# A change to a kernel

A Trainium2 kernel in raw Bass. Each change is traced through the code before it is run; then its result is given, and at the end why.

## The inputs

From the reference program:

~~~python
kernel_name = 'mk_sandwich_d1_jaxref_r8_67650f'
_drawn_inputs = setup_inputs
def setup_inputs(seed: int=0):
    np.random.seed(seed)
    _w = jnp.asarray
    def _L0_attn_setup():
        import jax, jax.numpy as jnp
        import numpy as np
        B, T, C = (4, 512, 256)
        key = jax.random.key(seed)
        k0, k1, k2, k3 = jax.random.split(key, 4)
        s = 0.02
        x = jax.random.normal(k0, (B, T, C), jnp.float32)
        W_act = jax.random.normal(k1, (C, 2 * C), jnp.float32) * s
        W_val = jax.random.normal(k2, (C, C), jnp.float32) * s
        W_rec = jax.random.normal(k3, (C, 2 * C), jnp.float32) * s
        return {'x': x, 'W_act': W_act, 'W_val': W_val, 'W_rec': W_rec}
    _L0_attn_in = _L0_attn_setup()
    def _L0_ffn_setup():
        import jax, jax.numpy as jnp
        import numpy as np
        B, S, H = (2, 64, 256)
        E, I, K = (64, 176, 6)
        NS = 2
        SH_I = I * NS
        key = jax.random.key(seed)
        ks = jax.random.split(key, 6)
        s = 0.02
        return {'hidden_states': jax.random.normal(ks[0], (B, S, H), jnp.float32), 'gate_w': jax.random.normal(ks[1], (E, H), jnp.float32) * s, 'experts_w1': jax.random.normal(ks[2], (E, I, H), jnp.float32) * s, 'experts_w2': jax.random.normal(ks[3], (E, H, I), jnp.float32) * s, 'shared_gate_up': jax.random.normal(ks[4], (2 * SH_I, H), jnp.float32) * s, 'shared_down': jax.random.normal(ks[5], (H, SH_I), jnp.float32) * s}
    _L0_ffn_in = _L0_ffn_setup()
    _d = {'L0_attn_x': _L0_attn_in['x'], 'L0_attn_W_act': _L0_attn_in['W_act'], 'L0_attn_W_val': _L0_attn_in['W_val'], 'L0_attn_W_rec': _L0_attn_in['W_rec'], 'L0_ffn_gate_w': _L0_ffn_in['gate_w'], 'L0_ffn_experts_w1': _L0_ffn_in['experts_w1'], 'L0_ffn_experts_w2': _L0_ffn_in['experts_w2'], 'L0_ffn_shared_gate_up': _L0_ffn_in['shared_gate_up'], 'L0_ffn_shared_down': _L0_ffn_in['shared_down']}
    _x0 = _d['L0_attn_x']
    _d['L0_attn_x'] = jax.random.normal(jax.random.fold_in(jax.random.key(seed), 1), (2, 512, 256), dtype=_x0.dtype)
    del _x0
    return _d
def setup_inputs(seed=0):
    import zlib
    import numpy as np
    out = dict(_drawn_inputs(seed))
    spreads = {}
    factors = {}
    for name, (base, spread) in spreads.items():
        noise = np.random.default_rng([zlib.crc32(name.encode()), seed]).standard_normal(out[name].shape)
        drawn = base * np.exp(spread * noise) if base else spread * noise
        out[name] = jnp.asarray(drawn.astype(out[name].dtype))
    for name, factor in factors.items():
        out[name] = (out[name] * factor).astype(out[name].dtype)
    return out
~~~

## The kernel

This version passes the check below. Parts that the changes do not touch are left out, as marked.

~~~python
from contextlib import ExitStack
import concourse.bass as bass
from concourse import mybir
F32 = mybir.dt.float32
BF16 = mybir.dt.bfloat16
I32 = mybir.dt.int32
U32 = mybir.dt.uint32
U16 = mybir.dt.uint16
ALU = mybir.AluOpType
ACT = mybir.ActivationFunctionType
AX = mybir.AxisListType
P = 128
EPS = 1e-5
TOPK = 6
EXTRA = 2
RING = 8
SPAN = 1024
def moe_block(nc, x, w_act, w_rec, w_val, gate, pairs, w12, w2b, sgu, sd_a, sd_b, out):
    NTOK, C = x.shape
    NT = NTOK // P
    B = 2
    T = NTOK // B
    TB = T // P
    KC = C // P
    E = gate.shape[2]
    I = (w12.shape[2] - C) // KC
    IR = I - P
    HALF = 64
    PK = 2 * P + HALF + IR
    PW2 = KC * PK
    PW = pairs.shape[2]
    IS = sgu.shape[2] // 2
# ... lines 33 to 39 stand in the diff
    assert NT == 8 and KC == 2 and B == 2 and E % 2 == 0 and 0 < IR <= HALF and len(SC) == 3
    assert NTOK <= SPAN and PW == PW2 + 3 * C
    x_slots = nc.dram_tensor("x_slots", [E * SPAN + 2 * EXTRA * P, W], F32).ap()
    y_rows = nc.dram_tensor("y_rows", [YTRASH + (8 + EXTRA) * P, C], F32).ap()
    with ExitStack() as ctx:
        def sb(name, shape, dt=F32):
            return ctx.enter_context(nc.sbuf_tensor(name, shape, dt))
        def sem(name):
            return ctx.enter_context(nc.semaphore(name))
        bank = [ctx.enter_context(nc.psum_tensor(f"bank{i}", [P, 512], F32)) for i in range(8)]
        ident = sb("ident", [P, P])
        tri = sb("tri", [P, P], BF16)
        ones = sb("ones", [P, P], BF16)
        expert8 = sb("expert8", [P, TB, E], BF16)
# ... lines 54 to 66 left out
        x_sb = sb("x_sb", [P, NT, C])
        work = sb("work", [P, NT, C])
        work2 = sb("work2", [P, NT, C])
        early = sb("early", [P, 8 * W])
# ... lines 71 to 91 stand in the diff
        prob, cw = (r4_flat[:, NT * E * n:NT * E * (n + 1)].rearrange("p (c e) -> p c e", c=NT) for n in range(2))
        xz = r4_flat[:, 2 * NT * E:2 * NT * E + EXTRA * W].rearrange("p (n w) -> p n w", n=EXTRA)
        x2nT = sb("x2nT", [P, KC, NTOK])
        stats = sb("stats", [P, NT, 6])
# ... lines 96 to 100 left out
        nt0 = sb("nt0", [P, NT])
# ... lines 102 to 107 left out
        topk = sb("topk", [P, NT, 8])
# ... lines 109 to 111 left out
        wk = sb("wk", [P, NT, TOPK])
# ... lines 113 to 115 left out
        upto = sb("upto", [P, E])
        before = sb("before", [P, E])
        ext_no = sb("ext_no", [P, EXTRA, E])
        ext_e = sb("ext_e", [P, EXTRA, E])
        ext_a, ext_b, ext_m, ext_h = (attw[:, at:at + EXTRA * E].rearrange("p (n e) -> p n e", n=EXTRA)
                                      for at in range(12 * P, 16 * P, EXTRA * E))
        ext_s = sb("ext_s", [P, 3, EXTRA])
        ext_i = sb("ext_i", [P, 2 * EXTRA + 1], I32)
        ext_v = sb("ext_v", [P, EXTRA])
        ext_r = sb("ext_r", [P, EXTRA], U32)
        spare_no = sb("spare_no", [P, EXTRA])
# ... lines 127 to 134 left out
        lg_b, rank_b, count_b = bank[4], bank[5], bank[7]
        x_b, h_b, y_b = (bank[5], bank[7]), bank[0:2], (bank[2], bank[3], bank[4], bank[6])
# ... lines 137 to 148 left out
        norm_act = sem("norm_act")
# ... lines 150 to 181 left out
        count_ps = sem("count_ps")
        count_read = sem("count_read")
# ... lines 184 to 187 left out
        sent_first = [[sem(f"sent_first{u}_{p}") for p in range(3)] for u in range(2)]
        sent = [[sem(f"sent{k}_{p}") for p in range(2)] for k in range(TOPK)]
        token_done = sem("token_done")
# ... lines 191 to 195 left out
        dn_cp = sem("dn_cp")
        xg_in = [sem(f"xg_in{j}") for j in range(8)]
        w_ld = [sem(f"w_ld{j}") for j in range(2 * RING)]
        w_ext = [sem(f"w_ext{n}") for n in range(EXTRA)]
        ext_fill = sem("ext_fill")
        xz_in = [sem(f"xz_in{n}") for n in range(EXTRA)]
        tx_ps = sem("tx_ps")
        xT_done = sem("xT_done")
        h_ps = sem("h_ps")
        h_done = sem("h_done")
# ... lines 206 to 218 stand in the diff
        o_h = sem("o_h")
        o_y_ps = sem("o_y_ps")
        o_y = sem("o_y")
        def scattered(s):
            return 16 * (s // 8 + 1)
        UNIT = (range(0, TB), range(TB, TB + 2), range(TB + 2, NT))
        def is_extra(s):
# ... lines 226 to 231 stand in the diff
            return 16 * (1 + (q >= 2 * RING))
        QUADS = (2, 26)
        LATE = 4
        EXTRA_AT = 18
        in_loop = (*range(RING, RING + LATE), *range(2 * RING, E // 2))
        assert LATE * PW >= 5 * B * T
        UP = (1, 2, 4, 8)
        assert T % (2 * UP[-1]) == 0
        def parts(scratch, n):
            return tuple(scratch[:, k, 0:2 * n].rearrange("p (m n) -> p m n", m=2) for k in range(2))
        def factors(b, first, end, dist, scratch):
            n = (end - 1 - first) // (2 * dist) + 1
            return (Z[:, :, b, first:end:2 * dist], Z[:, :, b, first - dist:end - dist:2 * dist],
                    parts(scratch, n))
        CUT = 13 * T // 16
        def in_work(c):
            return work[:, c, :]
        def in_x(c):
            return x_sb[:, c, :]
        def in_sum(c):
            return sum_b[c // 2][:, C * (c % 2):C * (c % 2) + C]
        def in_row(c):
            return rows[:, c, 0:C]
        block = ctx.enter_context(nc.Block())
        @block.sync
        def _(sp):
            xt = x.rearrange("(c p) d -> p c d", p=P)
            for k in range(4):
                sp.dma_start(x_sb[:, 2 * k:2 * k + 2, :], xt[:, 2 * k:2 * k + 2, :]).then_inc(x_in[k], 16)
# ... lines 261 to 268 left out
            slots = x_slots[0:E * SPAN].rearrange("(e r) w -> r e w", r=SPAN)[0:P]
            sp.dma_start(x_slots[E * SPAN:E * SPAN + EXTRA * P].rearrange("(n r) w -> r n w", r=P), empty_rows[:, 0:EXTRA, :]
# ... lines 271 to 273 left out
            yr = y_rows[0:YTRASH].rearrange("(k p c) d -> p k c d", k=TOPK, c=NT)
            def load_pair(q):
                sp.dma_start(w_all[:, home(q), :], pairs[q]).then_inc(w_ld[home(q)], 16)
            def load_rows(s):
                sp.dma_start(xg[:, s % 8, :], x_slots[SPAN * s:SPAN * s + P, :]).then_inc(xg_in[s % 8], 16)
            for q in (*range(RING), *range(RING + LATE, 2 * RING)):
                load_pair(q)
            for p in range(3):
                sp.wait_ge(sent_first[0][p], 16 * TOPK * TB // 3)
                sp.wait_ge(sent_first[1][p], 16 * TOPK * 2 // 3)
            for s in range(8):
                if s < TOPK:
                    for p in range(2):
                        sp.wait_ge(sent[TOPK - 1 - s][p], 16)
                load_rows(s)
            def extra_rows(n):
                sp.wait_ge(ext_fill, 16 * EXTRA)
                r = sp.value_load(ext_i[0:1, EXTRA + n:EXTRA + n + 1], min_val=0, max_val=E * SPAN + (EXTRA - 1) * P)
                sp.dma_start(xz[:, n, :], x_slots[bass.ds(r, P), :]).then_inc(xz_in[n], 16)
            def extra_expert(n):
                return sp.value_load(ext_i[0:1, n:n + 1], min_val=0, max_val=E - 1)
            def extra_first(n, e):
                by_k = w12[bass.ds(e, 1)].rearrange("e p n -> p (e n)")[:, 0:KC * I].rearrange("p (k i) -> p k i", k=KC)
# ... lines 297 to 299 left out
            def extra_second(n, e):
                one = w12[bass.ds(e, 1)].rearrange("e p n -> p (e n)")
                sp.dma_start(wx[:, PW2 + C * n:PW2 + C * n + C], one[:, KC * I:KC * I + C]).then_inc(w_ext[n], 16)
# ... lines 303 to 309 stand in the diff
                        extra_rows(n)
                    elif s == EXTRA_AT + 8 * n + 2:
                        e = extra_expert(n)
# ... lines 313 to 315 left out
                n = 2 * ((s - LATE) // 5) + ((s - LATE) % 5 == 2)
                if s >= LATE and (s - LATE) % 5 in (0, 2) and n < len(in_loop):
                    q = in_loop[n]
# ... lines 319 to 324 stand in the diff
                    sp.wait_ge(scat[s % 8], scattered(s))
                for k in range(TOPK):
                    sp.dma_start(yr[:, k], zeros[:].unsqueeze(1).to_broadcast([P, NT, C])).then_inc(y_zero, 16)
                sp.wait_ge(y_zero, 16 * TOPK)
                with sp.Fori(0, E) as e:
# ... lines 330 to 347 stand in the diff
        def _(pool):
            pool.memset(ident[:], 0.0).then_inc(consts, 1)
            pool.wait_ge(consts, 1)
            pool.affine_select(out=ident[:], in_=ident[:], compare_op=ALU.not_equal, fill=1.0, base=0,
# ... lines 352 to 355 left out
            pool.memset(ones[:], 1.0).then_inc(consts, 1)
            pool.wait_ge(consts, 6)
            pool.affine_select(out=tri[:], in_=ones[:], compare_op=ALU.is_gt, fill=0.0, base=0,
# ... lines 359 to 366 left out
            pool.iota(spare_no[:], [[P, EXTRA]], base=E * SPAN, channel_multiplier=0,
                      allow_small_or_imprecise_dtypes=True).then_inc(consts, 1)
            pool.iota(turn_no[:, 0:TB], [[TOPK * NTOK + 1, TB]], base=TOPK * NTOK, channel_multiplier=NT,
                      allow_small_or_imprecise_dtypes=True).then_inc(consts, 1)
            pool.iota(turn_no[:, TB:NT], [[2, 2], [TOPK * NTOK + 1, 2]], base=TOPK * NTOK + TB, channel_multiplier=NT,
                      allow_small_or_imprecise_dtypes=True).then_inc(consts, 1)
            pool.memset(below[:, :, E:E + 2], 2e38).then_inc(consts, 1)
            pool.iota(expert8[:], [[0, TB], [SPAN // P, E]], base=0, channel_multiplier=0,
                      allow_small_or_imprecise_dtypes=True).then_inc(consts, 1)
            pool.iota(ext_no[:], [[1, EXTRA], [0, E]], base=0, channel_multiplier=0,
                      allow_small_or_imprecise_dtypes=True).then_inc(consts, 1)
            pool.iota(ext_e[:], [[0, EXTRA], [1, E]], base=0, channel_multiplier=0,
                      allow_small_or_imprecise_dtypes=True).then_inc(consts, 1)
            steps = [0]
            def mark(ins):
                steps[0] += 1
                ins.then_inc(pool_chain, 1)
            def link(ins):
                mark(ins)
                pool.wait_ge(pool_chain, steps[0])
            def scale(b, t0):
# ... lines 388 to 395 left out
                link(pool.tensor_tensor(Z[:, :, b, t0:], Z[:, :, b, t0:],
                                        inv[:, b:b + 1, t0:].to_broadcast([P, 2, T - t0]), ALU.mult))
            def level(b, first, dist):
                hi, lo, (pr, pi) = factors(b, first, T, dist, prod_pool)
                n = hi.shape[2]
                mark(pool.tensor_tensor(pr, lo[:, 0:1].to_broadcast([P, 2, n]), hi, ALU.mult))
                link(pool.tensor_tensor(pi, lo[:, 1:2].to_broadcast([P, 2, n]), hi[:, ::-1], ALU.mult))
                mark(pool.tensor_tensor(hi[:, 0], pr[:, 0], pi[:, 0], ALU.subtract))
# ... lines 404 to 410 left out
            def send(u):
                pool.wait_ge(slot_done, u + 1)
                wide = len(UNIT[u])
                for n in range(TOPK * wide):
                    k, c = TOPK - 1 - n // wide, UNIT[u][n % wide]
                    if n >= 3 and u < 2:
                        pool.wait_ge(sent_first[u][n % 3], 16 * (n // 3))
                    if n >= 3 and u == 2:
                        pool.wait_ge(sent[TOPK - 1 - (n - 3) // 2][(n - 3) % 2], 16)
                    pool.indirect_dma_start(x_slots, bass.IndirectOffsetOnAxis(
                        ap=slot_i[:, c, k:k + 1], axis=0), rows[:, c, :], None
# ... lines 422 to 426 left out
            for s in range(NB):
                if s == 4:
# ... lines 429 to 431 left out
                    pool.iota(xz[:, :, C:W].bitcast(U16), [[P, EXTRA], [0, E]], base=YTRASH + 8 * P, channel_multiplier=1
                              ).then_inc(pos_done, 1)
                    pool.wait_ge(pos_done, 2)
                    for n in range(EXTRA):
                        pool.indirect_dma_start(x_slots, bass.IndirectOffsetOnAxis(
                            ap=ext_r[:, n:n + 1], axis=0), xz[:, n, :], None).then_inc(ext_fill, 16)
                pool.wait_ge(y_done, s + 1)
# ... lines 439 to 444 stand in the diff
                act.wait_ge(var_done, q + 1)
                act.activation(rs0[:, c0:c0 + n], ve[:, c0:c0 + n], ACT.Abs_reciprocal_sqrt).then_inc(rs_act, 1)
            def normalise(q, dst, src, c0, first=2, n=TB):
                act.wait_ge(rstd_done, q + 1)
                act.wait_ge(shift_done, q + 1)
                for c in range(c0 + first, c0 + n):
                    act.activation(dst(c), src(c), ACT.Identity, bias=shift[:, c:c + 1],
                                   scale=rstd[:, c:c + 1]).then_inc(norm_act, 1)
# ... lines 453 to 474 left out
            def gate_silu(n):
                rows = SC[n % 3][1]
# ... lines 477 to 479 left out
                act.activation(gsil[0:rows, n % 2, :], bank[2 * (n % 2)][0:rows, :], ACT.Silu).then_inc(gu_sil, 1)
            def copy_down(k):
                act.wait_ge(dn_ps, k + 1)
                act.activation(work[:, 2 * k:2 * k + 2, :], dn_b[k][:].rearrange("p (c d) -> p c d", c=2),
                               ACT.Copy).then_inc(dn_cp, 1)
            def turned(u):
                first, n, w = UNIT[u][0], len(UNIT[u]), P * (UNIT[u][0] % TB)
# ... lines 487 to 492 left out
            for k in range(KC):
                act.wait_ge(xnT_ps, k + 1)
                act.activation(xnT[:, k, 0, 1:T + 1], bank[k][:], ACT.Copy).then_inc(xnT_act, 1)
# ... lines 496 to 500 left out
            act.activation(xnT[:, 1, 1, 1:T + 1], bank[3][:], ACT.Copy).then_inc(xnT_act, 1)
# ... lines 502 to 533 left out
            for t in range(NP):
# ... lines 535 to 542 left out
                for s in (2 * t, 2 * t + 1):
                    if E // 2 <= s < E // 2 + LOW * NT:
                        c, k = divmod(s - E // 2, LOW)
                        act.wait_ge(wk_done, 1)
                        act.activation(diag[:, c, k, :], ident[:], ACT.Copy, scale=wk[:, c, k:k + 1]).then_inc(diag_done, 1)
            act.wait_ge(ext_done, 1)
            with act.If(act.value_load(ext_i[0:1, 2 * EXTRA:2 * EXTRA + 1], min_val=0, max_val=1)):
                act.wait_ge(y_ps, NP)
                with act.Fori(0, E * NT) as n:
                    act.wait_ge(o_h_ps, n + 1)
                    act.activation(hT[:, 0, 0:P], h_b[0][:, 0:P], ACT.Silu).then_inc(o_h, 1)
                    act.activation(hT_r[0:IR, 0, :], h_b[0][0:IR, P:2 * P], ACT.Silu).then_inc(o_h, 1)
# ... lines 555 to 558 left out
        def _(pe):
            WARM = 30
            def turn(b, src, dst):
                for k in range(KC):
                    for j in range(TB):
                        mm = pe.transpose(dst[k][:, P * j:P * j + P], src(TB * b + j)[:, P * k:P * k + P], ident[:])
                    yield mm
            def turn_unit(u):
                first, b = UNIT[u][0], UNIT[u][0] // TB
                for k in range(KC):
                    for c in UNIT[u]:
                        mm = pe.transpose(x2T_b[b][k][:, P * (c % TB):P * (c % TB) + P], in_row(c)[:, P * k:P * k + P],
                                          ident[:])
                    mm.then_inc(x2T_ps, 1)
            def product_z(b):
                for m in range(2):
                    for k in range(2 * KC):
                        late = k // KC
                        mm = pe.matmul(bank[4 + 2 * b + m][:], wact_sb[:, k, m, :], xnT[:, k % KC, b, late:late + T],
                                       start=(k == 0), stop=(k == 2 * KC - 1))
                    mm.then_inc(z_ps, 1)
            def product_r(c):
                b, j = c // TB, c % TB
                for k in range(2 * KC):
                    at = P * j + k // KC
                    mm = pe.matmul(bank[c // 2][:, C * (c % 2):C * (c % 2) + C], xnT[:, k % KC, b, at:at + P],
                                   wrec_sb[:, k, :], start=(k == 0), stop=(k == 2 * KC - 1))
                if c % 2:
                    mm.then_inc(r_ps, 1)
            def product_v(k):
                for c in (2 * k, 2 * k + 1):
                    b = c // TB
                    for m in range(2):
                        mm = pe.matmul(bank[4 + c // 2][:, C * (c % 2):C * (c % 2) + C],
                                       Z[:, m, b, P * (c % TB):P * (c % TB) + P], wval_sb[:, m, :],
                                       start=(m == 0), stop=(m == 1))
                mm.then_inc(v_ps, 1)
            def logits(u):
                for c in UNIT[u]:
                    for k in range(KC):
                        mm = pe.matmul(bank[4][:, E * c:E * c + E], x2nT[:, k, P * c:P * c + P], gate_sb[:, k, :],
                                       start=(k == 0), stop=(k == KC - 1))
                mm.then_inc(lg_ps, 1)
            def down(k):
                for c in (2 * k, 2 * k + 1):
                    for j, (_, rows) in enumerate(SC):
                        w = sda_sb[:, j, :] if j < 2 else sdb_sb[:]
                        mm = pe.matmul(dn_b[k][:, C * (c % 2):C * (c % 2) + C],
                                       hidT[0:rows, j, P * c:P * c + P], w, start=(j == 0), stop=(j == 2))
                mm.then_inc(dn_ps, 1)
            def gate_up(n, gs=(0, 1)):
                half, (at, rows) = n // 3, SC[n % 3]
# ... lines 611 to 614 left out
                for g in gs:
                    for k in range(KC):
                        mm = pe.matmul(bank[2 * (n % 2) + g][0:rows, :], sgu_sb[:, k, IS * g + at:IS * g + at + rows],
                                       x2nT[:, k, T * half:T * half + T], start=(k == 0), stop=(k == KC - 1))
                if g == 1:
                    mm.then_inc(gu_ps, 1)
            def rank(u):
# ... lines 622 to 625 left out
                for t in range(1, z):
                    c0 = max(a, t)
                    pe.matmul(rank_b[:, E * c0:E * z], ones[:], mask[:, c0 - t:z - t, :].rearrange("p c e -> p (c e)"),
                              start=False, stop=False)
                pe.matmul(rank_b[:, E * a:E * z], ones[:], expert8[:, 0:z - a, :].rearrange("p c e -> p (c e)"),
                          start=False, stop=True).then_inc(rank_ps, 1)
            def counts():
# ... lines 633 to 639 stand in the diff
            pe.wait_ge(consts, 8)
            for _ in range(WARM):
                pe.transpose(bank[7][:, 0:P], ident[:], ident[:])
            pe.wait_ge(norm_dve, 2)
            pe.wait_ge(norm_act, 2)
            for mm in turn(0, in_work, bank[0:2]):
                mm.then_inc(xnT_ps, 1)
# ... lines 647 to 650 left out
            pe.wait_ge(norm_act, 4)
            for mm in turn(1, in_work, bank[2:4]):
                mm.then_inc(xnT_ps, 1)
# ... lines 654 to 669 left out
            pe.wait_ge(norm_act, 8)
# ... lines 671 to 691 left out
            pe.wait_ge(norm_act, 10)
# ... lines 693 to 698 left out
            pe.wait_ge(norm_act, 12)
# ... lines 700 to 718 left out
            pe.wait_ge(dn_cp, 1)
            down(2)
            pe.wait_ge(dn_cp, 2)
# ... lines 722 to 738 left out
            def rest(t):
                w = weights(2 * t)
                for k in range(KC):
                    for i in range(2):
                        r, n = HALF * i, (HALF, IR)[i]
                        at = PK * k + 2 * P + r
                        mm = pe.matmul(h_b[t % 2][r:r + n, 2 * P:3 * P], w[:, at:at + n],
                                       xT[:, t % 4, i, k, :], start=(k == 0), stop=(k == KC - 1))
                mm.then_inc(h_ps, 1)
            def output(*ts):
# ... lines 749 to 756 left out
                for t in ts:
                    for i in range(2):
                        mm = pe.matmul(y_b[2 * (t % 2) + i][:, 0:C], hT[:, t % 4, P * i:P * i + P],
                                       weights(2 * t)[:, PW2 + C * i:PW2 + C * i + C], start=False, stop=True)
                    mm.then_inc(y_ps, 1)
            def turn_rows(t):
                if t >= 2:
                    pe.wait_ge(xT_done, t - 1)
                for i in range(2):
                    s = 2 * t + i
                    if is_extra(s):
                        pe.wait_ge(xz_in[s - X0], 16)
                    else:
                        pe.wait_ge(xg_in[expert(s) % 8], 16 * (expert(s) // 8 + 1))
                    src = xz[:, s - X0, :] if is_extra(s) else xg[:, expert(s) % 8, :]
                    for k in range(KC):
                        at = C * i + P * k
                        mm = pe.transpose(x_b[t % 2][:, at:at + P], src[:, P * k:P * k + P], ident[:])
                mm.then_inc(tx_ps, 1)
            pe.wait_ge(rank_read, 3)
            pe.wait_ge(count_read, 1)
            pe.wait_ge(dn_cp, 4)
# ... lines 779 to 797 left out
            for t in range(QUADS[1], NP):
                if t > QUADS[1] and t + 1 < NP:
# ... lines 800 to 802 left out
                if t == QUADS[1]:
                    output(t - 2, t - 1)
                else:
# ... lines 806 to 812 stand in the diff
                pe.matmul(h_b[0][:], ident[:], x2nT[:, 0, 0:T], start=True, stop=True)
            pe.wait_ge(ext_done, 1)
            with pe.If(pe.value_load(ext_i[0:1, 2 * EXTRA:2 * EXTRA + 1], min_val=0, max_val=1)):
                with pe.Fori(0, E) as e:
                    pe.wait_ge(o_ld, 32 * e + 32)
                    for c in range(NT):
                        for k in range(KC):
                            pe.matmul(h_b[0][:, 0:P], ow12[:, I * k:I * k + P], x2nT[:, k, P * c:P * c + P],
                                      start=(k == 0), stop=(k == KC - 1))
                        for k in range(KC):
                            mm = pe.matmul(h_b[0][0:IR, P:2 * P], ow12[:, I * k + P:I * k + I],
                                           x2nT[:, k, P * c:P * c + P], start=(k == 0), stop=(k == KC - 1))
                        mm.then_inc(o_h_ps, 1)
                        pe.wait_ge(o_h, 2 * NT * e + 2 * c + 2)
                        pe.wait_ge(o_y, NT * e + c + 1)
                        pe.matmul(y_b[0][:, 0:C], hT[:, 0, 0:P], ow12[:, KC * I:KC * I + C], start=True, stop=False)
                        pe.matmul(y_b[0][:, 0:C], hT_r[0:IR, 0, :], ow2b, start=False, stop=True).then_inc(o_y_ps, 1)
# ... lines 830 to 850 stand in the diff
            count = [0]
            def mark(ins):
                count[0] += 1
                ins.then_inc(d, 1)
            def settle():
                dve.wait_ge(d, count[0])
            def link(ins):
                mark(ins)
                settle()
            def stats_of(src, cs):
                for c in cs:
                    mark(dve.bn_stats(stats[:, c, :], src(c)))
                settle()
                for c in cs:
                    mark(dve.bn_aggr(mv[:, c, :], stats[:, c, :]))
            def variances(c0, n=TB):
                settle()
                cs = slice(c0, c0 + n)
                dve.tensor_scalar(ve[:, cs], mv[:, cs, 1], EPS, None, ALU.add).then_inc(var_done, 1)
            def sharpen(q, c0, n=TB):
                cs = slice(c0, c0 + n)
                dve.wait_ge(rs_act, q + 1)
                link(dve.scalar_tensor_tensor(nt0[:, cs], rs0[:, cs], -0.5, rs0[:, cs], ALU.mult, ALU.mult))
                link(dve.tensor_tensor(nt1[:, cs], nt0[:, cs], ve[:, cs], ALU.mult))
                dve.scalar_tensor_tensor(rstd[:, cs], nt1[:, cs], 1.5, rs0[:, cs], ALU.add, ALU.mult
                                         ).then_inc(rstd_done, 1)
                dve.wait_ge(rstd_done, q + 1)
                dve.scalar_tensor_tensor(shift[:, cs], mv[:, cs, 0], -1.0, rstd[:, cs], ALU.mult, ALU.mult
# ... lines 879 to 883 left out
            for b in range(B):
# ... lines 885 to 887 left out
                variances(TB * b)
                sharpen(b, TB * b)
                normalise(b, in_work, in_x, TB * b)
            dve.wait_ge(xnT_ps, 3)
            dve.tensor_copy(xnT[:, 0, 1, 1:T + 1], bank[2][:]).then_inc(xnT_dve, 1)
# ... lines 893 to 911 left out
            def gate_up(n):
                half, rows = n // 3, SC[n % 3][1]
                dve.wait_ge(gu_sil, n + 1)
                dve.tensor_tensor(hidT[0:rows, n % 3, T * half:T * half + T], gsil[0:rows, n % 2, :],
                                  bank[2 * (n % 2) + 1][0:rows, :], ALU.mult).then_inc(gu_mul, 1)
# ... lines 917 to 940 left out
            def added(k):
                cs = slice(2 * k, 2 * k + 2)
                dve.wait_ge(norm_dve, 5 + 2 * k)
                dve.wait_ge(norm_act, 5 + 2 * k)
                link(dve.tensor_tensor(x_sb[:, cs, :], x_sb[:, cs, :], work[:, cs, :], ALU.add))
                stats_of(in_x, (2 * k, 2 * k + 1))
            def columns(u):
                first, n, w = UNIT[u][0], len(UNIT[u]), P * (UNIT[u][0] % TB)
                dve.wait_ge(x2T_ps, 2 * u + 1)
                dve.tensor_copy(x2nT[:, 0, P * first:P * (first + n)], x2T_b[first // TB][0][:, w:w + P * n]
# ... lines 951 to 953 left out
            def choose(h):
                cs = UNIT[h]
                at = slice(cs[0], cs[-1] + 1)
# ... lines 957 to 960 left out
                for c in cs:
                    mark(dve.max(top8[:, c, :], below[:, c, :]))
                settle()
                for c in cs:
                    mark(dve.match_replace(left[:, c, :], top8[:, c, :], below[:, c, :], 3e38))
                settle()
                dve.tensor_scalar(mask[:, at, :], left[:, at, 0:E], 2.5e38, None, ALU.is_gt).then_inc(mask_done, 1)
                dve.wait_ge(mask_done, h + 1)
                link(dve.tensor_tensor_scan(prob[:, at, :].rearrange("p c e -> p (c e)"),
                                            mask[:, at, :].rearrange("p c e -> p (c e)"), zeros[:, 0:E * len(cs)],
                                            0.0, ALU.add, ALU.add))
                mark(dve.scalar_tensor_tensor(rows[:, at, C:W].bitcast(U16), prob[:, at, :], -float(NTOK),
                                              turn_no[:, at].unsqueeze(2).to_broadcast([P, len(cs), E]), ALU.mult, ALU.add))
            def place(h):
                cs = UNIT[h]
                at = slice(cs[0], cs[-1] + 1)
# ... lines 977 to 980 left out
                dve.wait_ge(rank_read, h + 1)
                for c in cs:
                    mark(dve.max(topk[:, c, :], key[:, c, :]))
# ... lines 984 to 989 stand in the diff
                if n == 0:
                    dve.wait_ge(lg_exp, 1)
                    link(dve.tensor_tensor(cw, prob, mask[:], ALU.mult))
                elif n == 1:
                    link(dve.tensor_reduce(wsum[:], cw, AX.X, ALU.add))
                elif n == 2:
                    link(dve.reciprocal(wnorm[:], wsum[:]))
                elif n == 3:
                    link(dve.tensor_tensor(cw, cw, wnorm[:].unsqueeze(2).to_broadcast(every), ALU.mult))
                elif n % 3 == 1:
                    link(dve.tensor_tensor(prob, key[:], topk[:, :, k:k + 1].to_broadcast(every), ALU.is_equal))
                elif n % 3 == 2:
                    link(dve.tensor_tensor(prob, prob, cw, ALU.mult))
                elif k < TOPK - 1:
                    link(dve.tensor_reduce(wk[:, :, k], prob, AX.X, ALU.add))
                else:
                    dve.tensor_reduce(wk[:, :, k], prob, AX.X, ALU.add).then_inc(wk_done, 1)
            shape = [P, EXTRA, E]
            before_b, upto_b = before[:].unsqueeze(1).to_broadcast(shape), upto[:].unsqueeze(1).to_broadcast(shape)
            count_all = total[:].unsqueeze(1).to_broadcast(shape)
            def count_blocks():
                dve.wait_ge(count_ps, 1)
                dve.tensor_copy(total[:], count_b[:, 0:E]).then_inc(count_read, 1)
                dve.wait_ge(count_read, 1)
                link(dve.tensor_scalar(full_i[:], total[:], float(P - 1), None, ALU.add))
                link(dve.tensor_scalar(full_i[:], full_i[:], 7, None, ALU.arith_shift_right))
# ... lines 1016 to 1021 stand in the diff
                link(dve.scalar_tensor_tensor(ext_m, ext_no[:], 1.0, before_b, ALU.add, ALU.subtract))
                link(dve.tensor_tensor(ext_a, ext_a, ext_b, ALU.mult))
                link(dve.tensor_tensor(ext_b, ext_a, ext_e[:], ALU.mult))
                link(dve.tensor_reduce(ext_s[:, 0, :], ext_b, AX.X, ALU.add))
                mark(dve.tensor_tensor(ext_h, ext_e[:], ext_s[:, 0, :].unsqueeze(2).to_broadcast(shape), ALU.is_equal))
                link(dve.scalar_tensor_tensor(ext_b, ext_e[:], float(SPAN // P), ext_m, ALU.mult, ALU.add))
                link(dve.scalar_tensor_tensor(ext_b, ext_b, -float(E * SPAN // P), ext_no[:], ALU.add, ALU.subtract))
                link(dve.tensor_tensor(ext_b, ext_a, ext_b, ALU.mult))
                link(dve.tensor_reduce(ext_s[:, 1, :], ext_b, AX.X, ALU.add))
                link(dve.scalar_tensor_tensor(ext_b, ext_m, -float(P), count_all, ALU.mult, ALU.add))
                link(dve.tensor_tensor(ext_b, ext_a, ext_b, ALU.mult))
                link(dve.tensor_reduce(ext_s[:, 2, :], ext_b, AX.X, ALU.add))
                mark(dve.tensor_copy(ext_i[:, 0:EXTRA], ext_s[:, 0, :]))
                link(dve.scalar_tensor_tensor(ext_s[:, 1, :], ext_s[:, 1, :], float(P), spare_no[:], ALU.mult, ALU.add))
                mark(dve.tensor_copy(ext_i[:, EXTRA:2 * EXTRA], ext_s[:, 1, :]))
                link(dve.tensor_scalar(ext_v[:], ext_s[:, 2, :], row_no[:, 0:1], None, ALU.is_le))
                link(dve.scalar_tensor_tensor(ext_s[:, 1, :], ext_s[:, 1, :], -float(EXTRA * P), spare_no[:],
                                              ALU.add, ALU.subtract))
# ... lines 1040 to 1046 stand in the diff
            running_max(0)
            dve.tensor_scalar(Z[:, :, 0, CUT:], Z[:, :, 0, CUT:], 1.0, None, ALU.add).then_inc(z_plus, 1)
            dve.wait_ge(inv_act, 1)
            dve.wait_ge(pk, 1)
# ... lines 1051 to 1054 left out
            for m in range(2):
                mark(dve.scalar_tensor_tensor(Z[:, m, 0, 0:CUT], Z[:, m, 0, 0:CUT], 1.0, v, ALU.add, ALU.mult))
            settle()
# ... lines 1058 to 1061 left out
            for dist in UP[::-1]:
                level(0, 3 * dist - 1, T, dist)
            dve.tensor_copy(nt0[:, 0:1], nt0[:, 0:1]).then_inc(kv_done, 1)
# ... lines 1065 to 1074 left out
            mark(dve.scalar_tensor_tensor(Z[:, 0, 1, :], Z[:, 0, 1, :], 1.0, v, ALU.add, ALU.mult))
            choose(0)
            mark(dve.scalar_tensor_tensor(Z[:, 1, 1, :], Z[:, 1, 1, :], 1.0, v, ALU.add, ALU.mult))
            settle()
            place(0)
            for dist in UP:
                level(1, 2 * dist - 1, T, dist)
            scan_blocks(1)
            dve.tensor_copy(nt0[:, 0:1], nt0[:, 0:1]).then_inc(scan_mid, 1)
            level(1, 3 * UP[-1] - 1, T, UP[-1])
            for dist in UP[-2::-1]:
                level(1, 3 * dist - 1, T, dist)
            dve.tensor_copy(nt0[:, 0:1], nt0[:, 0:1]).then_inc(kv_done, 1)
# ... lines 1088 to 1109 left out
            normalise(7, in_row, in_x, 6, 1)
            choose(1)
            columns(2)
            place(1)
# ... lines 1114 to 1119 stand in the diff
            gate_up(3)
            dve.wait_ge(consts, 18)
            count_blocks()
            find_extra()
            gate_up(4)
            gate_up(5)
            def take_rows(t):
# ... lines 1127 to 1131 left out
                if is_extra(s):
                    link(dve.tensor_tensor(ext_h, ext_h, xz[:, :, C:W].bitcast(U16), ALU.mult))
                    link(dve.tensor_reduce(ext_s[:, 2, :], ext_h, AX.X, ALU.add))
                    dve.tensor_copy(token_i[:, s % 32:s % 32 + 2], ext_s[:, 2, :]).then_inc(token_done, 1)
                else:
                    at = 2 * (W * (expert(s) % 8) + C) + expert(s)
                    dve.tensor_copy(token_i[:, s % 32:s % 32 + 2], early[:].bitcast(U16)[:, at:at + 2 * W + 2:2 * W + 1]
                                    ).then_inc(token_done, 1)
            def take_output(t):
                dve.wait_ge(y_ps, t + 1)
                for s in (2 * t, 2 * t + 1):
# ... lines 1143 to 1148 stand in the diff
            take_rows(2)
            take_rows(3)
            take_output(1)
            for a in range(*QUADS, 2):
                take_rows(a + 2)
                take_rows(a + 3)
                for n in range(2 * a - 8, min(2 * a - 4, 4 + 3 * TOPK)):
# ... lines 1156 to 1160 left out
            for t in range(QUADS[1], NP):
                if t > QUADS[1] and t + 1 < NP:
                    take_rows(t + 1)
# ... lines 1164 to 1204 stand in the diff
    import concourse.bacc as bacc
    from concourse.bass_utils import run_bass_kernel_spmd
    x = np.asarray(L0_attn_x)
    bx, tx, C = x.shape
    KC = C // P
    E, I, _ = L0_ffn_experts_w1.shape
    IS = L0_ffn_shared_down.shape[1]
    def by_k(w):
        w = np.asarray(w)
        return w.T.reshape(w.shape[1] // P, P, w.shape[0]).transpose(1, 0, 2)
    w_act = by_k(L0_attn_W_act).reshape(P, 2 * KC, C // 2, 2).transpose(0, 1, 3, 2)
    w_val = np.asarray(L0_attn_W_val).T.reshape(C // 2, 2, C)
    w1 = np.asarray(L0_ffn_experts_w1).transpose(0, 2, 1).reshape(E, KC, P, I).transpose(0, 2, 1, 3)
    w2 = np.asarray(L0_ffn_experts_w2).transpose(0, 2, 1)
    sd = np.asarray(L0_ffn_shared_down).T
    IR, HALF = I - P, 64
# ... lines 1221 to 1223 left out
    first = np.concatenate([by_pair[..., 0, 0:P], by_pair[..., 1, 0:P], rest], axis=3).reshape(E // 2, P, -1)
    tail = np.zeros((E // 2, P, C), np.float32)
    tail[:, 0:IR], tail[:, HALF:HALF + IR] = w2[0::2, P:], w2[1::2, P:]
    arrays = {
# ... lines 1228 to 1232 left out
        "pairs": np.concatenate([first, w2[0::2, 0:P], w2[1::2, 0:P], tail], axis=2),
# ... lines 1234 to 1246 left out
~~~

## The check

Each version is built for the chip and then run in the instruction-level simulator with its race detector on. The run must end, and the outputs must be finite and agree with the reference within bounds. A version can fail by a data race, a semaphore race, a deadlock, NaN or inf, wrong values, a read of memory that it has not written, or a refusal by the build. The simulator fills memory that was never written with NaN and refuses most reads of bytes that still belong to an earlier tile. The race detector takes semaphore waits and drains, with what follows from them, as order. Queue order serves between TensorE's matmuls and transposes, except in the row-tile case below; on another engine it does not order a compute instruction's write after an earlier compute instruction's read, whatever the distance. It also counts as data races, when nothing orders them, two engines on one PSUM bank and 32-partition quadrant, reads included; two matmuls from different row tiles of one tiling mode into one bank and quadrant; and two Pool instructions in which different Q7 cores both read or both write the same 16 partitions, the cores being counted from each operand's start partition. A wait on an engine's compute instruction covers its earlier compute instructions. Most reads of SBUF or PSUM bytes last written under another tensor's name are refused, padding included.

## Change 1, to the kernel above

~~~diff
--- before.py
+++ after.py
@@ -33,7 +33,7 @@
     SC = [(0, P), (P, P), (2 * P, IS - 2 * P)]
     NB = E + EXTRA
     NP = NB // 2
-    X0 = E - 8
+    X0 = E - 20
     W = C + E // 2
     YTRASH = TOPK * NTOK
     assert EXTRA == 2 and X0 % 2 == 0
@@ -71,21 +71,23 @@
         xnT = early[:, 0:KC * B * (T + 1)].rearrange("p (k b t) -> p k b t", k=KC, b=B)
         xg = early[:].rearrange("p (n w) -> p n w", n=8)
         zbuf = sb("zbuf", [P, 2 * B * T])
+        late = sb("late", [P, 2, NT], BF16)
+        late_no = sb("late_no", [P, 1])
         Z = zbuf[:].rearrange("p (m b t) -> p m b t", m=2, b=B)
         yS = zbuf[:].rearrange("p (n d) -> p n d", n=8)
         rows = sb("rows", [P, NT, W])
+        part = rows[:].rearrange("p n w -> p (n w)")[:, 0:NT * C].rearrange("p (c d) -> p c d", c=NT)
         w_all = sb("w_all", [P, 2 * RING, PW])
         w_flat = w_all[:].rearrange("p j w -> p (j w)")
-        LOW = TOPK // 2
-        ya = [w_flat[:, NT * C * n:NT * C * (n + 1)].rearrange("p (c d) -> p c d", c=NT) for n in range(TOPK)]
-        yb = w_flat[:, 0:2 * NT * C].rearrange("p (k c d) -> p k c d", k=2, c=NT)
+        LOW = 2
+        ya = [w_flat[:, NT * C * n:NT * C * (n + 1)].rearrange("p (c d) -> p c d", c=NT) for n in range(TOPK)][::-1]
         def scan_part(n, k):
             at = RING * PW + B * T * n
             return w_flat[:, at:at + B * T].rearrange("p (k t) -> p k t", k=k)
         mag2, inv, peak = (scan_part(n, B) for n in range(3))
         prod, prod_pool = (scan_part(n, 2) for n in (3, 4))
         hidT = sb("hidT", [P, 3, NTOK])
-        diag = hidT[:].rearrange("p a t -> p (a t)").rearrange("p (c k t) -> p c k t", c=NT, k=LOW)
+        diag = hidT[:].rearrange("p a t -> p (a t)")[:, 0:NT * LOW * P].rearrange("p (c k t) -> p c k t", c=NT, k=LOW)
         empty_rows = hidT[:].rearrange("p a t -> p (a t)")[:, 0:8 * W].rearrange("p (n w) -> p n w", n=8)
         r4 = sb("r4", [P, NT, C])
         r4_flat = r4[:].rearrange("p c d -> p (c d)")
@@ -206,13 +208,16 @@
         y_ps = sem("y_ps")
         y_done = sem("y_done")
         scat = [sem(f"scat{j}") for j in range(8)]
-        ya_in = {k: sem(f"ya_in{k}") for k in range(2, TOPK)}
+        ya_in = {k: sem(f"ya_in{k}") for k in range(1, TOPK)}
         yb_in = [sem(f"yb_in{p}") for p in range(4)]
+        late_done = sem("late_done")
+        late_ps = sem("late_ps")
         wk_done = sem("wk_done")
         diag_done = sem("diag_done")
         high_done = sem("high_done")
         sum_ps = sem("sum_ps")
         fin_dve = sem("fin_dve")
+        fin_pool = sem("fin_pool")
         out_done = sem("out_done")
         o_ld = sem("o_ld")
         o_h_ps = sem("o_h_ps")
@@ -226,6 +231,11 @@
             return X0 <= s < X0 + EXTRA
         def expert(s):
             return s if s < X0 else s - EXTRA
+        def position(e):
+            return e if e < X0 else e + EXTRA
+        EARLY = (E - 11, E - 7)
+        def complete(k):
+            return position(EARLY[TOPK - 1 - k] if k >= 4 else E - 1 - k)
         def home(q):
             return q % (2 * RING)
         def loaded(q):
@@ -303,7 +313,7 @@
                 sp.dma_start(wx[HALF * n:HALF * n + IR, PW2 + 2 * C:PW],
                              w2b[bass.ds(e, 1)].rearrange("e p n -> p (e n)")).then_inc(w_ext[n], 16)
             for s in range(E - 8):
-                sp.wait_ge(token_done, s // 2 + 1)
+                sp.wait_ge(token_done, position(s) // 2 + 1)
                 load_rows(s + 8)
                 for n in range(EXTRA):
                     if s == EXTRA_AT + 8 * n:
@@ -319,6 +329,13 @@
                     if q >= 2 * RING:
                         sp.wait_ge(y_ps, q - 2 * RING + 1)
                     load_pair(q)
+            def landed(first, k):
+                for s in range(first, complete(k) + 1):
+                    sp.wait_ge(scat[s % 8], scattered(s))
+            landed(complete(5) - 7, 5)
+            sp.dma_start(ya[5], yr[:, 5]).then_inc(ya_in[5], 16)
+            landed(complete(5) + 1, 4)
+            sp.dma_start(ya[4], yr[:, 4]).then_inc(ya_in[4], 16)
             with sp.If(sp.value_load(ext_i[0:1, 2 * EXTRA:2 * EXTRA + 1], min_val=0, max_val=1)):
                 sp.wait_ge(y_ps, NP)
                 for s in range(NB - 8, NB):
@@ -330,18 +347,18 @@
                     sp.wait_ge(o_y, e * NT + 1)
                     sp.dma_start(ow12, w12[bass.ds(e, 1)].rearrange("e p n -> p (e n)")).then_inc(o_ld, 16)
                     sp.dma_start(ow2b, w2b[bass.ds(e, 1)].rearrange("e p n -> p (e n)")).then_inc(o_ld, 16)
-            for s in range(NB - TOPK - 8, NB - TOPK):
-                sp.wait_ge(scat[s % 8], scattered(s))
-            for k in range(TOPK)[::-1]:
-                s = NB - 1 - k
-                sp.wait_ge(scat[s % 8], scattered(s))
-                if k >= 2:
-                    sp.dma_start(ya[k], yr[:, k]).then_inc(ya_in[k], 16)
+            for k in (3, 2, 1):
+                landed(complete(k + 1) + 1, k)
+                sp.dma_start(ya[k], yr[:, k]).then_inc(ya_in[k], 16)
+            landed(complete(1) + 1, 0)
             for p in range(4):
-                sp.dma_start(yb[:, :, 2 * p:2 * p + 2, :], yr[:, 0:2, 2 * p:2 * p + 2, :]).then_inc(yb_in[p], 16)
+                sp.dma_start(ya[0][:, 2 * p:2 * p + 2, :], yr[:, 0, 2 * p:2 * p + 2, :]).then_inc(yb_in[p], 16)
             outv = out.rearrange("(c p) d -> p c d", p=P)
             for k in range(4):
-                sp.wait_ge(fin_dve, k + 1)
+                if k < 3:
+                    sp.wait_ge(fin_pool, k + 1)
+                else:
+                    sp.wait_ge(fin_dve, 1)
                 sp.dma_start(outv[:, 2 * k:2 * k + 2, :], work[:, 2 * k:2 * k + 2, :]).then_inc(out_done, 16)
             sp.wait_ge(out_done, 64)
         @block.gpsimd
@@ -439,6 +456,10 @@
                 pool.wait_ge(token_done, s // 2 + 1)
                 pool.indirect_dma_start(y_rows, bass.IndirectOffsetOnAxis(ap=token_i[:, s % 32:s % 32 + 1].bitcast(U32), axis=0),
                                         yS[:, s % 8, :], None).then_inc(scat[s % 8], 16)
+            for p in range(3):
+                cs = slice(2 * p, 2 * p + 2)
+                pool.wait_ge(norm_act, 14 + 2 * p)
+                pool.tensor_tensor(work[:, cs, :], work[:, cs, :], x_sb[:, cs, :], ALU.add).then_inc(fin_pool, 1)
         @block.scalar
         def _(act):
             def first_rsqrt(q, c0, n=TB):
@@ -633,7 +654,10 @@
                 for t in range(NT):
                     mm = pe.matmul(count_b[:, 0:E], ones[:], mask[:, t, :], start=(t == 0), stop=(t == NT - 1))
                 mm.then_inc(count_ps, 1)
-            KEEP = 10
+                pe.wait_ge(late_done, 1)
+                pe.matmul(count_b[:, E:E + 2 * NT], ones[:], late[:].rearrange("p k c -> p (k c)"), start=True, stop=True
+                          ).then_inc(late_ps, 1)
+            KEEP = 9
             def keep_warm(b, n):
                 for _ in range(n):
                     pe.matmul(b[:], ident[:], attw[:, 0:2 * C], start=True, stop=True)
@@ -806,7 +830,7 @@
                     output(t - 1)
             output(NP - 1)
             def add_rows(k, c, rows):
-                return pe.matmul(in_sum(c), diag[:, c, k, :], rows, start=(k == 2 and c % 2 == 0),
+                return pe.matmul(in_sum(c), diag[:, c, k, :], rows, start=(k == 1 and c % 2 == 0),
                                  stop=(k == 0 and c == 1))
             pe.wait_ge(h_done, 2 * NP)
             for _ in range(KEEP):
@@ -830,21 +854,17 @@
             pe.wait_ge(diag_done, LOW * NT)
             pe.wait_ge(xT_done, NP)
             pe.wait_ge(y_done, NB)
-            pe.wait_ge(ya_in[LOW], 16)
-            for _ in range(KEEP // 2):
-                pe.matmul(h_b[0][:], ident[:], x2nT[:, 0, 0:T], start=True, stop=True)
-            pe.wait_ge(ya_in[2], 16)
+            pe.wait_ge(ya_in[1], 16)
             for c in range(NT):
-                add_rows(2, c, ya[2][:, c, :])
+                add_rows(1, c, ya[1][:, c, :])
             for p in range(4):
                 pe.wait_ge(yb_in[p], 16)
                 for c in (2 * p, 2 * p + 1):
-                    for k in (1, 0):
-                        mm = add_rows(k, c, yb[:, k, c, :])
+                    mm = add_rows(0, c, ya[0][:, c, :])
                 if p:
                     pe.wait_ge(high_done, 1)
-                    pe.matmul(in_sum(2 * p), ident[:], work[:, 2 * p, :], start=False, stop=False)
-                    mm = pe.matmul(in_sum(2 * p + 1), ident[:], work[:, 2 * p + 1, :], start=False, stop=True)
+                    pe.matmul(in_sum(2 * p), ident[:], part[:, 2 * p, :], start=False, stop=False)
+                    mm = pe.matmul(in_sum(2 * p + 1), ident[:], part[:, 2 * p + 1, :], start=False, stop=True)
                 mm.then_inc(sum_ps, 1)
         @block.vector
         def _(dve):
@@ -984,6 +1004,11 @@
                 settle()
                 dve.tensor_scalar(slot_i[:, at, 0:TOPK], topk[:, at, 0:TOPK], -1.0, None, ALU.add
                                   ).then_inc(slot_done, 1)
+            def find_late():
+                mark(dve.tensor_scalar(late[:, 0, :], topk[:, :, 5], float(SPAN * (EARLY[0] + 1)), None, ALU.is_gt))
+                settle()
+                dve.tensor_scalar(late[:, 1, :], topk[:, :, 4], float(SPAN * (EARLY[1] + 1)), None, ALU.is_gt
+                                  ).then_inc(late_done, 1)
             def weigh(n):
                 every = [P, NT, E]
                 k = (n - 4) // 3
@@ -1016,6 +1041,9 @@
                 link(dve.tensor_scalar(full[:], full_i[:], -1.0, 0.0, ALU.add, ALU.max))
                 link(dve.tensor_tensor_scan(upto[:], full[:], zeros[:, 0:E], 0.0, ALU.add, ALU.add))
                 link(dve.tensor_tensor(before[:], upto[:], full[:], ALU.subtract))
+                dve.wait_ge(late_ps, 1)
+                link(dve.tensor_reduce(late_no[:], count_b[:, E:E + 2 * NT], AX.X, ALU.add))
+                link(dve.scalar_tensor_tensor(late_no[:], late_no[:], float(EXTRA + 1), upto[:, E - 1:E], ALU.mult, ALU.add))
             def find_extra():
                 mark(dve.tensor_tensor(ext_a, before_b, ext_no[:], ALU.is_le))
                 mark(dve.tensor_tensor(ext_b, upto_b, ext_no[:], ALU.is_gt))
@@ -1040,7 +1068,7 @@
                 link(dve.tensor_tensor(ext_s[:, 1, :], ext_s[:, 1, :], ext_v[:], ALU.mult))
                 link(dve.tensor_scalar(ext_s[:, 1, :], ext_s[:, 1, :], row_no[:, 0:1], float(EXTRA * P), ALU.add, ALU.add))
                 link(dve.tensor_tensor(ext_r[:], ext_s[:, 1, :], spare_no[:], ALU.add))
-                link(dve.tensor_scalar(ext_i[:, 2 * EXTRA:], upto[:, E - 1:E], float(EXTRA), None, ALU.is_gt))
+                link(dve.tensor_scalar(ext_i[:, 2 * EXTRA:], late_no[:], float(EXTRA), None, ALU.is_gt))
                 dve.tensor_copy(nt0[:, 0:1], ext_s[:, 0, 0:1]).then_inc(ext_done, 1)
             dve.wait_ge(z_sq, 2)
             dve.tensor_tensor(mag2[:, 0, :], sq[:, 0, 0, :], sq[:, 1, 0, :], ALU.add).then_inc(mag_done, 1)
@@ -1114,6 +1142,7 @@
             choose(2)
             gate_up(1)
             place(2)
+            find_late()
             gate_up(2)
             dve.tensor_tensor(prob, below[:, :, 0:E], top8[:, :, 2:3].to_broadcast([P, NT, E]), ALU.subtract
                               ).then_inc(lg_sub, 1)
@@ -1143,6 +1172,15 @@
                     if s >= 8:
                         dve.wait_ge(scat[s % 8], scattered(s - 8))
                     dve.tensor_copy(yS[:, s % 8, :], y_b[s % 4][:, 0:C]).then_inc(y_done, 1)
+            def add_high(k, cs):
+                if k == 5:
+                    dve.wait_ge(dn_cp, 4)
+                    dve.wait_ge(wk_done, 1)
+                dve.wait_ge(ya_in[k], 16)
+                for c in cs:
+                    mark(dve.scalar_tensor_tensor(part[:, c, :], ya[k][:, c, :], wk[:, c, k:k + 1],
+                                                  work[:, c, :] if k == 5 else part[:, c, :], ALU.mult, ALU.add))
+                settle()
             take_rows(0)
             take_rows(1)
             take_output(0)
@@ -1164,41 +1202,34 @@
                 if t == QUADS[1]:
                     take_output(t - 2)
                 take_output(t - 1)
+                if t >= NP - 2:
+                    add_high(5, range(TB * (t - NP + 2), TB * (t - NP + 3)))
             take_output(NP - 1)
+            add_high(4, range(NT))
             with dve.If(dve.value_load(ext_i[0:1, 2 * EXTRA:2 * EXTRA + 1], min_val=0, max_val=1)):
                 dve.wait_ge(dn_cp, 4)
-                dve.tensor_copy(nt0[:, 0:1], nt0[:, 0:1]).then_inc(o_y, 1)
+                dve.tensor_copy(part, work[:]).then_inc(o_y, 1)
                 with dve.Fori(0, E) as e:
                     dve.wait_ge(o_y, e * NT + 1)
                     for c in range(NT):
                         dve.wait_ge(o_y_ps, e * NT + c + 1)
-                        dve.scalar_tensor_tensor(work[:, c, :], y_b[0][:, 0:C], cw[:, c, bass.ds(e, 1)],
-                                                 work[:, c, :], ALU.mult, ALU.add).then_inc(o_y, 1)
+                        dve.scalar_tensor_tensor(part[:, c, :], y_b[0][:, 0:C], cw[:, c, bass.ds(e, 1)],
+                                                 part[:, c, :], ALU.mult, ALU.add).then_inc(o_y, 1)
                 dve.wait_ge(o_y, E * NT + 1)
-            def final_add(p):
-                cs = slice(2 * p, 2 * p + 2)
-                dve.wait_ge(norm_act, 14 + 2 * p)
-                dve.tensor_tensor(work[:, cs, :], work[:, cs, :], x_sb[:, cs, :], ALU.add).then_inc(fin_dve, 1)
-            dve.wait_ge(dn_cp, 4)
-            dve.wait_ge(wk_done, 1)
-            for k in range(LOW, TOPK)[::-1]:
-                dve.wait_ge(ya_in[k], 16)
-                for c in range(NT):
-                    mark(dve.scalar_tensor_tensor(work[:, c, :], ya[k][:, c, :], wk[:, c, k:k + 1], work[:, c, :],
-                                                  ALU.mult, ALU.add))
-                settle()
+            for k in (3, 2):
+                add_high(k, range(NT))
             dve.tensor_copy(nt0[:, 0:1], nt0[:, 0:1]).then_inc(high_done, 1)
             for p in range(4):
                 dve.wait_ge(sum_ps, p + 1)
                 if p == 0:
                     link(dve.tensor_tensor(work[:, 0:2, :], sum_b[0][:].rearrange("p (c d) -> p c d", c=2),
-                                           work[:, 0:2, :], ALU.add))
+                                           part[:, 0:2, :], ALU.add))
                 stats_of(in_sum if p else in_work, (2 * p, 2 * p + 1))
                 variances(2 * p, 2)
-                if p:
-                    final_add(p - 1)
                 sharpen(8 + p, 2 * p, 2)
-            final_add(3)
+            dve.wait_ge(norm_act, 20)
+            dve.tensor_tensor(work[:, NT - 2:NT, :], work[:, NT - 2:NT, :], x_sb[:, NT - 2:NT, :], ALU.add
+                              ).then_inc(fin_dve, 1)
 def kernel(L0_attn_x, L0_attn_W_act, L0_attn_W_val, L0_attn_W_rec, L0_ffn_gate_w, L0_ffn_experts_w1,
            L0_ffn_experts_w2, L0_ffn_shared_gate_up, L0_ffn_shared_down):
     import numpy as np
~~~

### Trace

1. The diff, in order.
- X0: 44 for 56. E=64, NB=66, NP=33, W=288.
- New SBUF `late` [P,2,8] BF16 and `late_no` [P,1]. `part` views `rows`. `ya` is reversed, `yb` goes, LOW=2, `diag` is narrower.
- Semaphores: ya_in[1], late_done, late_ps, fin_pool are new. Helpers `position`, `EARLY`, `complete`.
- sp: token_done wait by position, early loads of ya[5] and ya[4], later loads by `complete`, output waits.
- pool: three final adds.
- pe: late count into bank 7, KEEP 9, sums over k=1,0 only, identity adds from `part`.
- dve: find_late, late_no, changed flag, add_high, fallback on `part`, last add only.

2. Positions. `position(53)`=55, `position(57)`=59, then complete(3..0)=62,63,64,65. xg reuse: at s=0 the wait is token_done 1, at s=43 it is 22, at s=44 it is position 46, so 24, and at s=55 it is 29. Each equals the tile holding that expert plus one. take_rows(28) comes before the final tiles, so sp is not held for ever. `expert(s)` is used in xg_in and in the token address. X0 is even, so the pair 44,45 is t=22.

3. Do the extra rows arrive in time for t=22? extra_rows(1) is issued at s=26 on token_done 14, and extra_expert(1) at s=28. Both precede position 44. `pe.wait_ge(xz_in[s - X0], 16)` guards the read. Tile 22 now falls in the quad phase (QUADS 2..26); the quad body and weights() are left out, but the printed take_rows, turn_rows and output test is_extra or pass through weights(2t).

4. ya storage. PK=368, PW2=736, PW=1504. ya[5] is columns 0–2047, homes 0 and 1 (pairs 16, 17). ya[4] is 2048–4095, homes 1 and 2. ya[0] is 10240–12287, homes 6 to 8 (pair 24, t=25). `landed(48, 5)` waits for scatters 48..55, hence y_done of position 55, hence y_ps 28. Every pair through t=27 has been read, so no live weights are overwritten.

5. Is yr[:,5] complete after position 55? Rows are numbered `TOPK*NTOK + token - NTOK*count`, so the lowest expert has k=5. Overflow rows sit at positions 44 and 45, earlier. find_late tests key > 1024*54 = 55296. key is slot+1 (slot_i subtracts 1), and the largest key of expert 53 is 55296, not greater. For k=4, expert 57 bounds at 58*1024 in the same way. A token outside adds 3 to late_no, and 3 > EXTRA raises the flag. For k≤3, the k-th highest expert is at most 63-k, matching complete. Later scatters write other rows; each scat slot is reused only after `dve.wait_ge(scat[s % 8], scattered(s - 8))`, so the waits are unambiguous.

6. Flag raised? DVE overwrites `part` with `work`, dropping the early terms, and sp loads zeros for k=3..0. o_ld waits for o_y, which follows add_high(4). The drop is consistent. With about 96 rows per expert the late condition is also very unlikely.

7. `late` and bank 7. topk is settled in place before slot_i; the first late write is settled, and the second increments late_done. PE waits late_done, then writes count_b columns 64..79 with start=True; the count group is closed and its data is kept. Question: can DVE's `tensor_copy(total[:], count_b[:, 0:E])`, waiting only count_ps, meet the late matmul in bank 7? DVE runs gate_up(3) before count_blocks; that waits gu_sil 4, which needs PE's gate_up(3). If PE issues counts() before its gate_up(3), the wait covers the late matmul. The call of counts() is left out. It needs all masks, as rank(2) does, and on DVE find_late precedes gate_up(2) and gate_up(3), which suits a call between rank(2) and gate_up(3). That cannot be settled further here.

8. Could the late_done wait deadlock? find_late needs place(2), hence rank_read 3 and DVE's gate_up(1). Counts placed after rank(2) and gate_up(1) has no cycle. The order is again in left-out lines; no printed line shows a cycle.

9. The DVE late_no reduction reads bank 7 after count_read was raised. Does turn_rows(1), writing bank 7, meet it? PE first waits `dn_cp` 4, so down(3), which reads hidT of DVE's gate_up(5), issued after count_blocks and find_extra. The hidT dependency has to be waited for, though that line is not printed; with it the reduction is over.

10. `part` on `rows`. The first write is add_high(5) at t=31. sp waited every sent_first before loading rows and all twelve `sent` semaphores between the first loads, and ya_in[5] comes from sp later, so they are done. The bytes keep the name `rows`. The first write takes `work` as input after dn_cp 4; chunks 0–3 at t=31 and 4–7 at t=32 cover all eight before add_high(4).

11. Does DVE block itself? At t=31, ya[5] needs output of t=27, already taken. After take_output(32), ya[4] needs t=29. No cycle.

12. PE sums. diag is 8*2*128 = 2048 of 3072 columns; ACT fills s=32..47, sixteen in all, equal to LOW*NT. wk is complete on DVE at a=14, before tile 16. In each sum bank, k=1 with even c starts and clears the bits, odd c overwrites clear bits, and k=0 accumulates. `part` for p≥1 is added after high_done; p=0 is added by DVE. ya_in[1] covers ya[1], yb_in each quarter of ya[0]. The removed wait on ya_in[2] moved to DVE, the new reader.

13. Tail. Earlier norm_act total is 12, then two per quarter: 14, 16, 18 for pool, 20 for DVE. Each quarter writes its own columns of `work`, all operands are SBUF float32 and legal on Pool, and PE no longer reads work. sp waits fin_pool 1..3, then fin_dve 1. nt0's reuse follows link waits on later DVE instructions. New names grow SBUF by tens of bytes.

14. `late = k // KC` in product_z is local to that function, so counts still sees the tensor.

15. Weighing. No printed line yields a certain fault. The riskiest access is the late matmul in bank 7 beside DVE's count read, closed by the gu_sil wait of gate_up(3) if counts() precedes it on PE; a race comes next in likelihood, a deadlock after. The forecast is a pass.

Verdict before the run: it passes the check (chance of passing: 66 in 100).

### Result

The version failed with a data race.

~~~text
PsumBankConflict: PSUM bank conflict (core 0): DVE READ(bank7) and the earlier PE WRITE(bank7) both use PSUM bank 7, partitions 0-31, and nothing orders them: the earlier instruction is PE instruction #197 and engine DVE is only synchronized with PE instructions through #196.
Prior Instruction I-1635 :  PE Matmult wait:S[late_done]>=1 out=[dt.float32@bank7_set+64:[[512, 128], [1, 16]]] in=[dt.bfloat16@late_set:[[16, 128], [1, 16]], dt.bfloat16@ones_set:[[128, 128], [1, 128]]] start_tensor_calc=True stop_tensor_calc=True tile_size=(128, 128) tile_position=(0, 0)  update:S[late_ps]++1
Current Instruction I-3112 : DVE TensorCopy wait:S[count_ps]>=1 out=[dt.float32@total_set:[[64, 128], [1, 64]]] in=[dt.float32@bank7_set:[[512, 128], [1, 64]]]  update:S[count_read]++1
~~~

## Trying a fix

The earlier access is PE instruction #197, the late matmul that writes `bank7_set+64` and raises `late_ps`. The later one is DVE's `TensorCopy` of `count_b[:, 0:E]`. Its `count_ps` wait covers PE only through #196, the count matmul. The change added #197 directly behind it in `counts()`. Step 7 named this pair but cleared it through `gate_up(3)`, an order that rested on left-out lines and does not hold. Disjoint columns do not help within one bank. Any DVE read of bank 7 must therefore follow `late_ps`. The same slip stands at the end of `count_blocks`: the `late_no` reduction reads bank 7 after `count_read` has been raised, so that signal no longer says the bank is free. Moving the wait and the reduction ahead of the copy mends both.

~~~diff
--- before.py
+++ after.py
@@ -1035,4 +1035,6 @@
             def count_blocks():
                 dve.wait_ge(count_ps, 1)
+                dve.wait_ge(late_ps, 1)
+                link(dve.tensor_reduce(late_no[:], count_b[:, E:E + 2 * NT], AX.X, ALU.add))
                 dve.tensor_copy(total[:], count_b[:, 0:E]).then_inc(count_read, 1)
                 dve.wait_ge(count_read, 1)
@@ -1042,6 +1044,4 @@
                 link(dve.tensor_tensor_scan(upto[:], full[:], zeros[:, 0:E], 0.0, ALU.add, ALU.add))
                 link(dve.tensor_tensor(before[:], upto[:], full[:], ALU.subtract))
-                dve.wait_ge(late_ps, 1)
-                link(dve.tensor_reduce(late_no[:], count_b[:, E:E + 2 * NT], AX.X, ALU.add))
                 link(dve.scalar_tensor_tensor(late_no[:], late_no[:], float(EXTRA + 1), upto[:, E - 1:E], ALU.mult, ALU.add))
             def find_extra():
~~~

Both DVE reads of bank 7 now follow #197, and `count_read` is raised after both. The new wait adds no cycle: `late_done` comes from `find_late`, earlier on DVE, and the late matmul directly follows the count matmuls. No space is added, and `late_no` stays untouched until `upto` is ready. The remaining risk is a second fault that the first hid, in the moved extra tile, the early `ya` loads or the tail on Pool; a pass is likelier. Chance of passing: 77 in 100.

The patched version passed the check.

The run confirms that both bank 7 reads are now ordered, though the patched version was not run on a chip. The patch cures the race. That any DVE read of bank 7 "must" follow `late_ps` is too strict: a wait for `count_read` on PE in front of the late matmul would also order the copy against it. "The same slip" is false of the reduction: `late_ps` already preceded it. The fault there, if any, was its place after `count_read`.

## Why change 1 failed

The deciding rule is the check's: two engines on one bank and quadrant are a race, reads included, unless a wait orders them. Before the change nothing followed `count_ps` in `counts()`, and `pe.wait_ge(count_read, 1)` stood before PE's printed `turn_rows` use of the bank.

On a chip, overlap would harm: the Trainium skill's PSUM page reports an error and wrong reads, disjoint columns included. Not run there.

The trace in hindsight. Step 7 found the right pair and then let it go. It leaned on the `gu_sil` wait in DVE's `gate_up(3)`, which reaches PE's `gate_up(3)` only through ScalarE's `Silu`, on the condition that PE issues `counts()` first. The call of `counts()` is not printed, so that order was only a guess.

Step 15 kept the condition, "closed by the gu_sil wait of gate_up(3) if counts() precedes it on PE", and still forecast a pass on it. The run showed that this wait did not cover the late matmul.

The printed lines gave a warning. In `counts()` the increment of `count_ps` comes before the late matmul, and in `count_blocks` the `late_ps` wait came after the copy. No printed line orders the copy against the matmul, so a race deserved the forecast. Step 9 checked the later reduction and the reuse of the bank, but not this copy again. The patched version takes the `late_ps` wait in front of the copy.

To carry over. When a matmul is added to a PSUM bank after the one that signals its reader, check that each access to that bank and quadrant by another engine is ordered against the added matmul, even if the columns are disjoint: either the access waits for the matmul, or the matmul waits for the access to end. A wait on the earlier matmul does not cover a later one.
